# A change to a kernel

A Trainium2 kernel in raw Bass. Each change is traced through the code before it is run; then its result is given, and at the end why.

## The inputs

From the reference program:

~~~python
kernel_name = 'mk_gnn_ffn_d1_gnn_r8_1947c7'
~~~

The reference program's inputs, by name, type and shape:

~~~text
x: float32 [2500, 512]
src: int32 [40000]
dst: int32 [40000]
L0_gnn_W_e: float32 [8, 512, 64]
L0_gnn_W_r: float32 [8, 512, 64]
L0_gnn_a: float32 [8, 320]
L0_ffn_Wg: float32 [512, 8]
L0_ffn_W1: float32 [8, 512, 256]
L0_ffn_b1: float32 [8, 256]
L0_ffn_W2: float32 [8, 256, 512]
L0_ffn_b2: float32 [8, 512]
~~~

## The kernel

This version passes the check below. Parts that the changes do not touch are left out, as marked.

~~~python
from contextlib import ExitStack
import concourse.bass as bass
from concourse import mybir
F32 = mybir.dt.float32
BF16 = mybir.dt.bfloat16
I32 = mybir.dt.int32
U32 = mybir.dt.uint32
U16 = mybir.dt.uint16
ALU = mybir.AluOpType
ACT = mybir.ActivationFunctionType
AX_X = mybir.AxisListType.X
P = 128
N = 2500
F = 512
NB = -(-N // P)
TAIL = N - (NB - 1) * P
HEADS = 8
D = F // HEADS
CH = F // P
# ... lines 20 to 23 left out
GT = 4
G = Q // GT
STRIPS = 14
TG = G // STRIPS
SQ = Q // STRIPS
L = SQ * P
LC = GT * P
# ... lines 31 to 40 left out
NT = (2 * N + EXPERTS * (P - 1)) // P
STAT_ENDS = (8, 15, NB)
STAT_PARTS = (slice(0, 4), slice(4, 12), slice(12, NB))
RING, FLAT, LRING, SOON = 5, 3, 4, 1
# ... lines 45 to 47 left out
AHEAD = 6
HOME = GT * TW + F
WIDE_AT = (GT - 1) * TW
ROWS_ROOM = 2 * CH * LC * 2 + (RING - FLAT) * HOME
SLOTS = 2
HW = D + 1
def message_tile(n):
    return (G - 1 - n) * GT
def bcast(ap, axis, n):
    ap = ap.unsqueeze(axis)
    shape = list(ap.shape)
    shape[axis] = n
    return ap.to_broadcast(shape)
# ... lines 61 to 85 left out
def project_and_sort(nc, k, sem, x, src, dst, we, wr, a, table_d, both_d, he_d, local_d):
    x_sb, hrs = k["x_sb"], k["hrs"]
    XB, SB, XT, AR = 6, 6, 4, 4
    with ExitStack() as ctx:
# ... lines 90 to 93 left out
        a_all = s.sb("a_all", [P, HEADS, 4 * D])
# ... lines 95 to 107 left out
        sq = s.sb("sq", [P, SB, HEADS, D])
# ... lines 109 to 123 left out
        lo, span, odd = s.sb("pad_lo", [P, 1]), s.sb("pad_span", [P, 1]), s.sb("pad_odd", [P, 1])
# ... lines 125 to 131 left out
        spare = prod[:, :, :, :].rearrange("p c h d -> p (c h d)")
        whole, part = spare[:, 0:F].bitcast(I32), spare[:, F:2 * F].bitcast(I32)
        is_pad, whole_b = spare[:, 2 * F:3 * F], spare[:, 3 * F:3 * F + Q].bitcast(I32)
# ... lines 135 to 143 left out
        lines_made, ident_made, number_made, window_made, made = sem("lines_made"), sem("ident_made"), sem("number_made"), sem("window_made"), sem("constants_made")
# ... lines 145 to 151 left out
        loaded, tail_clear = sem("edges_loaded"), sem("tail_clear")
# ... lines 153 to 156 left out
        def on_sync(sp):
            sp.dma_start(src_i[:, :], src.rearrange("(p t) -> p t", t=EC)).then_inc(loaded, 16)
            sp.dma_start(dst_i[:, :], dst.rearrange("(p t) -> p t", t=EC)).then_inc(loaded, 16)
            load_x = lambda c: sp.dma_start(x_sb[:, 4 * c:4 * c + 4, :],
# ... lines 161 to 171 left out
            sp.dma_start(x_sb[:, 16:NB - 1, :],
                         x[2048:(NB - 1) * P, :].rearrange("(b p) f -> p b f", p=P)).then_inc(xin[4], 16)
            sp.wait_ge(tail_clear, 1)
            sp.dma_start(x_sb[0:TAIL, NB - 1, :], x[(NB - 1) * P:N, :]).then_inc(xin[4], 16)
            for half in range(2):
                for n, piece in enumerate((3, 4)):
                    sp.dma_start(k["raw_a"][half * D:(half + 1) * D, n, :],
                                 a.rearrange("(c t) f -> f c t", t=2)[piece * D:(piece + 1) * D, :, half],
                                 allow_slow_non_contiguous=True).then_inc(rawin, 16)
            for b in range(NB):
                sp.wait_ge(he_ready, b + 1)
                sp.dma_start(he_d[b * P:(b + 1) * P, :], he[:, b % 2, :]).then_inc(he_out[b % 2], 16)
# ... lines 184 to 193 left out
        def on_gpsimd(pool):
            link = Chain(made).on(pool)
# ... lines 196 to 204 left out
            pool.memset(x_sb[:, NB - 1, :], 0.0).then_inc(tail_clear, 1)
# ... lines 206 to 217 left out
            link(pool.memset(k["heads"][0:D, 30:31], 1.0))
            link(pool.memset(k["heads"][D:P, 31:32], 1.0))
# ... lines 220 to 239 left out
            for n in range(SOON):
                tg, st = ORDER[n]
                q = (st * TG + tg) * GT
                for t in range(GT):
                    wide = t == GT - 1
                    pool.indirect_dma_start(k["gd"][:, n, t * TW:HOME if wide else (t + 1) * TW], None, both_d if wide else table_d,
                                            bass.IndirectOffsetOnAxis(ap=k["target"][:, q + t:q + t + 1], axis=0)).then_inc(k["rows_in"][n], 16)
        def on_scalar(act):
            act.dma_start(a_all[:, :, 0:3 * D], a[:, 0:3 * D].partition_broadcast(P)).then_inc(ain, 16)
            act.dma_start(a_all[:, :, 3 * D:], a[:, 4 * D:].partition_broadcast(P)).then_inc(ain, 16)
            act.wait_ge(lines_made, 2)
            act.activation(root[0:1, 0:1], edge[0:1, 0:1], ACT.Sqrt).then_inc(rdone, 1)
            def tally(t):
                if t == 0:
                    act.wait_ge(loaded, 32)
# ... lines 255 to 260 left out
            def normalise(b):
# ... lines 262 to 264 left out
                act.activation(xn[:, b % 2, :], x_sb[:, b, :], ACT.Identity, bias=move[:, b:b + 1],
# ... lines 266 to 325 left out
        def on_tensor(pe):
# ... lines 327 to 333 left out
            def project_r(b):
# ... lines 335 to 337 left out
                for c in range(CH):
                    if b == 0:
                        pe.wait_ge(wrin, 16 * CH)
                    done = pe.matmul(r_ps[:, b % 2, :], xt[:, b % XT, c, :], w_r[:, c, :], start=(c == 0), stop=(c == CH - 1))
                    if c == CH - 1:
                        done.then_inc(hr_done, 1)
                    key_point(b, "r", c)
            def project_e(b):
# ... lines 346 to 349 left out
                for c in range(CH):
                    done = pe.matmul(e_ps[:, b % 2, :], xt[:, b % XT, c, :], w_e[:, c, :], start=(c == 0), stop=(c == CH - 1))
                    if c == CH - 1:
                        done.then_inc(he_done, 1)
# ... lines 354 to 403 left out
        def on_vector(dve):
# ... lines 405 to 407 left out
            def prepare(n, first):
                cols = STAT_PARTS[n]
                if first:
                    for b in range(cols.start, cols.stop):
                        if b % 4 == 0:
                            dve.wait_ge(xin[b // 4], 16 if b < 16 else 32)
                        dve.bn_stats(st[:, b, :], x_sb[:, b, :]).then_inc(stats, 1)
# ... lines 415 to 423 left out
            def weigh():
# ... lines 425 to 429 left out
                for w, piece, out in ((w4r, 2, dif[:, :, :]), (w4e, 0, lin[:, :, 0:HEADS]), (w4e, 1, lin[:, :, HEADS:])):
                    link(dve.tensor_tensor(prod[:, :, :, :], w, bcast(a_all[:, :, piece * D:(piece + 1) * D], 1, CH), ALU.mult))
# ... lines 432 to 434 left out
                link(dve.tensor_scalar(a_all[:, :, 3 * D:], a_all[:, :, 3 * D:], 0.5, None, ALU.mult))
            def finish(i):
# ... lines 437 to 439 left out
                link(dve.tensor_tensor(both, both, bcast(a_all[:, :, 3 * D:], 1, 2), ALU.mult))
# ... lines 441 to 483 left out
            def make_signs():
# ... lines 485 to 497 left out
                link(dve.tensor_tensor(lo[pads, :], span[pads, :], odd[pads, :], ALU.mult))
                link(dve.tensor_scalar(odd[pads, :], odd[pads, :], float(-TOP), float(TOP), ALU.mult, ALU.add))
                link(dve.tensor_tensor(lo[pads, :], odd[pads, :], lo[pads, :], ALU.subtract))
                link(dve.tensor_scalar(odd[pads, :], sign[pads, 0:1], -256.0, 256.0, ALU.mult, ALU.add))
                link(dve.tensor_scalar(span[pads, :], span[pads, :], float(-TOP), None, ALU.add))
            def insert_pads():
# ... lines 504 to 513 left out
                link(dve.tensor_scalar(now, now, lo[pads, :], None, ALU.add))
            link(dve.memset(key[0][:, :], float(TOP)))
            make_signs()
            dve.wait_ge(loaded, 32)
# ... lines 518 to 565 left out
            link(dve.scalar_tensor_tensor(k["target"][:, :], pad_b, float(-PAD), part_b, ALU.mult, ALU.add))
            dve.nop().then_inc(extracted, 1)
            link(dve.tensor_copy(whole, turn_in[:, :]))
            link(dve.tensor_scalar(part, whole, PAD, None, ALU.bitwise_and))
            link(dve.tensor_scalar(is_pad, part, float(PAD), None, ALU.is_equal))
            link(dve.tensor_scalar(part, whole, 12, P - 1, ALU.logical_shift_right, ALU.bitwise_and))
            dve.wait_ge(xn_ready, NB)
            link(dve.scalar_tensor_tensor(k["local_rows"][:, :], is_pad, float(P), part, ALU.mult, ALU.add))
            dve.nop().then_inc(extracted, 1)
            link(dve.tensor_scalar(part, whole, 12, None, ALU.logical_shift_right))
            link(dve.scalar_tensor_tensor(segment[:, :], part, 2.0, is_pad, ALU.mult, ALU.add))
            dve.nop().then_inc(key_out, 1)
            mark(dve.tensor_tensor(k["runs"][:, 1:F], segment[:, 1:F], segment[:, 0:F - 1], ALU.is_equal))
            split_lins()
            link(dve.tensor_scalar(k["tile_block_i"][:, :], whole_b, 19, None, ALU.logical_shift_right))
            link(dve.tensor_scalar(part_b, whole_b, 12, P - 1, ALU.logical_shift_right, ALU.bitwise_and))
            link(dve.scalar_tensor_tensor(k["local"][:, :], pad_b, float(P), part_b, ALU.mult, ALU.add))
            dve.wait_ge(key_turned, 6)
            link(dve.tensor_tensor(k["runs"][:, 0:1], segment[:, 0:1], k_ps[:, 0:1], ALU.is_equal))
            link(dve.memset(k["runs"][0:1, 0:1], 0.0))
            dve.wait_ge(k["dve_chain"].sem, k["dve_chain"].count)
            dve.nop().then_inc(extracted, 1)
        return dict(sync=on_sync, gpsimd=on_gpsimd, scalar=on_scalar, tensor=on_tensor, vector=on_vector)
def score_edges(nc, k, sem, a, table_d, both_d, local_d, he_d, early_d):
    PICK_AT, LEAD_AT = 2, 2 + TG + 1
    hrs, lins, att = k["hrs"], k["lins"], k["att"]
    raw, heads, cin = k["raw_a"], k["heads"], k["cin"]
    with ExitStack() as ctx:
        s = Space(nc, ctx)
        half = 2 * CH * LC
        ab, uv = (k["rows"][:, n * half:(n + 1) * half].rearrange("p (r c j) -> p r c j", r=2, c=CH) for n in range(2))
        gd_more = k["rows"][:, 2 * half:].rearrange("p (r w) -> p r w", w=HOME)
        home_of = lambda n: k["gd"][:, n % RING, :] if n % RING < FLAT else gd_more[:, n % RING - FLAT, :]
        rows_of = lambda n: home_of(n)[:, 0:GT * TW].rearrange("p (t w) -> p t w", w=TW)
        spread = k["spread"]
        hot = s.sb("hot_t", [P, 2, LC], BF16)
        home = k["x_sb"][:, :, :].rearrange("p b f -> p (b f)")[:, FLAT * HOME:]
        first = home[:, 0:LC]
        lin_sum = s.sb("lin_sum", [P, GT, HEADS])
        extra = s.sb("extra", [P, 2, GT, CH, 16, 2])
        spare = extra[0:1, :, :, :, :, :].rearrange("p r t c s h -> p (r t c s h)")
        hm = spare[:, 0:4 * P].rearrange("p (n c h s) -> p n c h s", n=4, c=CH, h=2)
        run = spare[:, 4 * P:6 * P].rearrange("p (n c h s) -> p n c h s", n=2, c=CH, h=2)
        al = s.sb("al", [P, L])
        pen = s.sb("pen", [P, L + 1], BF16)
        lead = s.sb("lead", [P, L], BF16)
        fw = s.sb("fw", [P, L])
        fpart = s.sb("fpart", [P, TG])
        ends = s.sb("ends", [P, 4])
        carry = s.sb("carry", [P, 2])
        gs_ps = s.ps("gs_ps", [P, 3, F])
        d_ps = s.ps("d_ps", [P, 2, LC])
        sc_ps = s.ps("sc_ps", [P, LC])
        lin_ps = s.ps("lin_ps", [P, 2, F])
        lin_row = lin_ps[:, 0, :]
        picked = sem("runs_picked")
        got, locs = k["rows_in"], k["locals_in"]
        lin_summed = sem("lin_summed")
        hots, gathered, dready, dturned = sem("hot_ready"), sem("src_rows"), sem("diff_ready"), sem("diff_turned")
        abr, ur, vr, red, extras = sem("abs_ready"), sem("u_ready"), sem("v_ready"), sem("reduced"), sem("extras_ready")
        kept = sem("strip_kept")
        early_out = [sem(f"early_out{j}") for j in range(RING)]
        ask, rows_up, cols_down = sem("carry_ask"), sem("carry_rows"), sem("carry_cols")
        shift_done, exped, att_turned, att_kept = sem("max_subtracted"), sem("exped"), sem("att_turned"), sem("att_kept")
        k.update(att_turned=att_turned, att_kept=att_kept)
        order = ORDER
        use = lambda n, t: GT * n + t + min(max(n - PICK_AT + 1, 0), TG + 1)
        def on_sync(sp):
            def keep_early(n):
                tg, st = order[n]
                lo = (st * TG + tg) * P
                sp.wait_ge(got[n % RING], 16 * GT * (n // RING + 1))
                sp.dma_start(early_d[lo:lo + P, :], home_of(n)[:, GT * TW:]).then_inc(early_out[n % RING], 16)
            for n in range(LRING, G):
                tg, st = order[n]
                sp.wait_ge(hots, n - LRING + 1)
                sp.dma_start(spread[:, n % LRING, :], local_d[st * TG + tg, :].partition_broadcast(P)).then_inc(locs[n % LRING], 16)
                keep_early(n - LRING)
            for n in range(G - LRING, G):
                keep_early(n)
            sp.wait_ge(dturned, CH * G)
            sp.wait_ge(extras, G)
            sp.wait_ge(red, G)
            for j in range(RING):
                sp.wait_ge(early_out[j], 16 * len(range(j, G, RING)))
            for n in range(AHEAD):
                lo = message_tile(n) // GT * P
                sp.dma_start(k["msg_rows"][:, n, (GT - 1) * F:], early_d[lo:lo + P, :]).then_inc(k["msg_row_loaded"][n], 16)
        def on_gpsimd(pool):
            for n in range(SOON, G):
                tg, st = order[n]
                r = n % RING
                if n >= RING:
                    pool.wait_ge(dturned, CH * (n - RING) + CH)
                    pool.wait_ge(extras, n - RING + 1)
                    pool.wait_ge(early_out[r], 16 * (n // RING))
                q = (st * TG + tg) * GT
                for t in range(GT):
                    wide = t == GT - 1
                    pool.indirect_dma_start(home_of(n)[:, t * TW:HOME if wide else (t + 1) * TW], None, both_d if wide else table_d,
                                            bass.IndirectOffsetOnAxis(ap=k["target"][:, q + t:q + t + 1], axis=0)).then_inc(got[r], 16)
            for j in range(FLAT, RING):
                pool.wait_ge(early_out[j], 16 * len(range(j, G, RING)))
            pool.wait_ge(dturned, CH * G)
            pool.wait_ge(extras, G)
            pool.wait_ge(red, G)
            for n in range(AHEAD):
                q = message_tile(n)
# ... lines 674 to 679 stand in the diff
            def one_hot(n):
                dve.wait_ge(locs[n % LRING], 16 * (n // LRING + 1))
                dve.tensor_scalar(hot[:, n % 2, :], spread[:, n % LRING, :], k["line"][:, :], None, ALU.is_equal).then_inc(hots, 1)
            def subtract(n, t):
                if t == 0:
                    dve.wait_ge(got[n % RING], 16 * GT * (n // RING + 1))
                dve.wait_ge(gathered, GT * n + t + 1)
                row = rows_of(n)[:, t, 0:F]
                dve.tensor_tensor(row, row, gs_ps[:, use(n, t) % 3, :], ALU.subtract).then_inc(dready, 1)
            def times(n, c):
                dve.wait_ge(ur, CH * n + c + 1)
                dve.tensor_tensor(uv[:, n % 2, c, :], uv[:, n % 2, c, :], ab[:, n % 2, c, :], ALU.mult).then_inc(vr, 1)
            def add_lin(n):
                tg, st = order[n]
                if tg >= 2 and st == 0:
                    dve.wait_ge(red, STRIPS * (tg - 1))
                dve.tensor_reduce(lin_sum[:, :, :], lin_ps[:, n % 2, 0:GT * 3 * HEADS].rearrange("p (t i h) -> p t h i", t=GT, i=3),
                                  AX_X, ALU.add).then_inc(lin_summed, 1)
                dve.wait_ge(lin_summed, n + 1)
                dve.tensor_tensor(extra[:, tg % 2, :, :, st, :], lin_sum[:, :, :].rearrange("p t (c h) -> p t c h", c=CH),
                                  rows_of(n)[:, :, F:TW].rearrange("p t (c h) -> p t c h", c=CH), ALU.add).then_inc(extras, 1)
            def penalties(t):
                n = t + PICK_AT
                width = LC if t < TG else 1
                dve.wait_ge(picked, t + 1)
                dve.tensor_scalar(pen[:, t * LC:t * LC + width], gs_ps[:, (use(n, 0) - 1) % 3, 0:width], -1.0, BIG,
                                  ALU.add, ALU.mult).then_inc(dready, 1)
            def lead_penalties(tg):
                lo, hi = tg * LC, (tg + 1) * LC
                if tg == 0:
                    dve.wait_ge(dready, use(TG + PICK_AT, 0))
                    mark(dve.memset(lead[:, 0:1], 0.0))
                    link(dve.tensor_tensor_scan(lead[:, 1:hi], pen[:, 1:hi], pen[:, 1:hi], 0.0, ALU.min, ALU.min))
                else:
                    link(dve.tensor_tensor_scan(lead[:, lo:hi], pen[:, lo:hi], pen[:, lo:hi], lead[:, lo - 1:lo], ALU.min, ALU.min))
                if tg == TG - 1:
                    mark(dve.tensor_tensor(ends[:, 0:1], lead[:, L - 1:L], pen[:, 0:1], ALU.add))
                    link(dve.tensor_tensor(ends[:, 2:3], lead[:, L - 1:L], pen[:, L:L + 1], ALU.add))
            def strip_scores(tg, step):
                lo, hi = tg * LC, (tg + 1) * LC
                if step == 0:
                    dve.wait_ge(kept, tg + 1)
                    link(dve.scalar_tensor_tensor(al[:, lo:hi], al[:, lo:hi], SLOPE, al[:, lo:hi], ALU.mult, ALU.max))
                if step == 1:
                    before = -BIG if tg == 0 else fw[:, lo - 1:lo]
                    link(dve.tensor_tensor_scan(fw[:, lo:hi], pen[:, lo:hi], al[:, lo:hi], before, ALU.add, ALU.max))
                if step == 2:
                    link(dve.tensor_tensor(first, al[:, lo:hi], lead[:, lo:hi], ALU.add))
                if step == 3:
                    link(dve.tensor_reduce(fpart[:, tg:tg + 1], first, AX_X, ALU.max))
            one_hot(0)
            link(dve.memset(extra[:, :, :, :, :, :], 0.0))
            inside = lambda n: 0 <= n < G
            for n in range(G + 2):
                if 0 <= n - PICK_AT <= TG:
                    penalties(n - PICK_AT)
                if n < G:
                    subtract(n, 0)
                if inside(n - 2):
                    times(n - 2, 3)
                if n < G:
# ... lines 741 to 763 left out
            dve.nop().then_inc(k["ends_counted"], 1)
            dve.tensor_reduce(k["through"][:, :], k["not_before"][:, :], AX_X, ALU.add).then_inc(k["ends_counted"], 1)
            for step in range(4):
                strip_scores(TG - 1, step)
            dve.wait_ge(k["dve_chain"].sem, k["dve_chain"].count)
            mark(dve.tensor_copy(ends[:, 1:2], fw[:, L - 1:L]))
            link(dve.tensor_reduce(ends[:, 3:4], fpart[:, :], AX_X, ALU.max))
            dve.nop().then_inc(ask, 1)
# ... lines 772 to 780 left out
            dve.nop().then_inc(ask, 1)
# ... lines 782 to 784 left out
            for tg in range(TG - 1, -1, -1):
                lo, hi = tg * LC, (tg + 1) * LC
                link(dve.scalar_tensor_tensor(fw[:, lo:hi], lead[:, lo:hi], carry[:, 0:1], fw[:, lo:hi], ALU.add, ALU.max))
                after = carry[:, 1:2] if tg == TG - 1 else fw[:, hi:hi + 1]
                link(dve.tensor_tensor_scan(fw[:, lo:hi][:, ::-1], pen[:, lo + 1:hi + 1][:, ::-1], fw[:, lo:hi][:, ::-1],
                                            after, ALU.add, ALU.max))
                dve.tensor_tensor(al[:, lo:hi], al[:, lo:hi], fw[:, lo:hi], ALU.subtract).then_inc(shift_done, 1)
        def on_tensor(pe):
# ... lines 793 to 858 left out
            pe.wait_ge(ask, 1)
# ... lines 860 to 862 left out
            pe.wait_ge(ask, 2)
# ... lines 864 to 866 left out
            for n in range(TG):
                tg = TG - 1 - n
                pe.wait_ge(exped, n + 1)
                if n >= 2:
                    pe.wait_ge(att_kept, n - 1)
                for t in range(GT):
                    lo = tg * LC + t * P
                    last = pe.transpose(d_ps[:, n % 2, t * P:(t + 1) * P], al[:, lo:lo + P], k["ident"][:, :])
                last.then_inc(att_turned, 1)
        def on_scalar(act):
# ... lines 877 to 891 left out
                    for c in range(CH):
                        weigh(n, c)
                if n >= STRIPS and n % STRIPS == 0:
                    keep(n // STRIPS - 1)
            for n in range(TG):
                tg = TG - 1 - n
                act.wait_ge(shift_done, n + 1)
                act.activation(al[:, tg * LC:(tg + 1) * LC], al[:, tg * LC:(tg + 1) * LC], ACT.Exp).then_inc(exped, 1)
                if n >= 1:
                    act.wait_ge(att_turned, n)
                    act.copy(att[:, (tg + 1) * GT:(tg + 2) * GT, :, :, :].rearrange("p t c s h -> p (t c s h)"),
                             d_ps[:, (n - 1) % 2, :]).then_inc(att_kept, 1)
            act.wait_ge(att_turned, TG)
            act.copy(att[:, 0:GT, :, :, :].rearrange("p t c s h -> p (t c s h)"), d_ps[:, (TG - 1) % 2, :]).then_inc(att_kept, 1)
        return dict(sync=on_sync, gpsimd=on_gpsimd, scalar=on_scalar, tensor=on_tensor, vector=on_vector)
def sum_messages(nc, k, sem, x, he_d, early_d, wg, xn_d):
    RING, ROWS = 4, AHEAD
    GB = 4
    LAST = STAT_ENDS[-2]
    COPIED_BY_DVE = (NB - 3, NB - 1)
    by_dve = lambda b: sum(c <= b for c in COPIED_BY_DVE)
    x_sb, acc, att = k["x_sb"], k["acc"], k["att"]
    accs = acc.rearrange("p (b h w) -> p b h w", h=HEADS, w=HW)
    st = k["st"]
    with ExitStack() as ctx:
        s = Space(nc, ctx)
        g = k["msg_rows"].rearrange("p r (t c h d) -> p r t c h d", t=GT, c=CH, h=2)
        msg = s.sb("msg", [P, RING, GT * HEADS * HW])
        msgs = msg[:, :, :].rearrange("p r (t c h w) -> p r t c h w", t=GT, c=CH, h=2)
        halves = msg[:, :, :].rearrange("p r (t j w) -> p r t j w", t=GT, j=2)
        hot = s.sb("hot", [P, RING, GT, P])
        small = k["rows"][:, ROWS * GT * F:]
        rden = small[:, 0:NB * HEADS].rearrange("p (b h) -> p b h", h=HEADS)
        mv = s.sb("mv2", [P, NB, 2])
        move = s.sb("move2", [P, NB])
        var = s.sb("var2", [P, NB])
        root = s.sb("root2", [P, NB])
        rstd = s.sb("rstd2", [P, NB])
        through_i = s.sb("tiles_through_i", [1, P], I32)
        wg_sb = small[:, NB * HEADS:NB * HEADS + CH * 32].rearrange("p (c e) -> p c e", c=CH)
        sum_parts = small[:, NB * HEADS + CH * 32:NB * HEADS + CH * 32 + 32]
        lt = hot[:, 0:2, :, :].rearrange("p r t n -> p r (t n)")
        xn = k["rows"][:, 0:NB * F].rearrange("p (b f) -> p b f", f=F)
        xt = msg[:, 0:2, 0:CH * GB * P].rearrange("p r (c n) -> p r c n", c=CH)
        m_ps = s.ps("m_ps", [P, SLOTS, 2, F])
        t_ps = s.ps("t_ps2", [P, 2, F])
        g_ps = s.ps("g_ps", [P, NB, EXPERTS])
        l_ps = m_ps[:, 0, :, :]
        half_of = lambda ap: ap.rearrange("p (j h) w -> p j (h w)", j=2)
        hots, summed = sem("m_weights_then_hots"), sem("m_tiles_summed_and_one")
        made = sem("m_made")
        got = k["msg_rows_in"]
        xback, clear = sem("x_back"), sem("x_tail_clear")
        freed, evacuated, ends, opened = sem("slot_free"), sem("block_out"), sem("ends_turned_then_ready"), sem("tile_may_be_summed")
        turns, slots, through, none, ends_counted = k["turns"], k["slots"], k["through"], k["none"], k["ends_counted"]
        att_turned, att_kept = k["att_turned"], k["att_kept"]
        rden_ready, scaled, xadd, stats = sem("rden_ready"), sem("acc_scaled"), sem("x_added"), sem("stats2")
        rready, rdone, normed, wgin, gate_made = sem("var_ready2"), sem("root_done2"), sem("norm_ready2"), sem("wg_in"), sem("gate_constants")
        xn_ready, xn_late, tp, xt_ready, gated = sem("xn_ready2"), sem("xn_late"), sem("x_turned2"), sem("xt_ready2"), sem("gated")
        scaled_act, xt_late = sem("acc_scaled_by_act"), sem("xt_ready_by_dve")
        SCALED_BY_ACT = (2, 4, 7, 9, 12, 14)
# ... lines 953 to 960 stand in the diff
        def wait_normal(eng, b):
            if b < LAST:
                eng.wait_ge(xn_ready, b + 1)
            else:
                eng.wait_ge(xn_late, b - LAST + 1)
        def on_sync(sp):
            def open_group(n):
                q = first_tile(n)
                _, turn = nc.values_load_multi_w_load_instructions(
                    turns[0:1, q:q + GT], engines=[mybir.EngineType.SP], min_val=1, max_val=NB,
                    skip_runtime_bounds_check_because="NB less a tile's block, which is below NB, in 16 bits")
                sp.wait_ge(hots, 2 * (n + 1))
                for t in range(GT - 1, -1, -1):
# ... lines 974 to 988 stand in the diff
                    rows = P if b < NB - 1 else TAIL
                    sp.dma_start(x_sb[0:rows, b, :], x[b * P:b * P + rows, :]).then_inc(xback, 16)
                if b == NB:
                    sp.wait_ge(gate_made, 1)
                    sp.dma_start(wg_sb[:, :, 0:EXPERTS], wg.rearrange("(c p) e -> p c e", p=P)).then_inc(wgin, 16)
            for b in range(0, NB, 2):
                wait_normal(sp, b + 1)
                if b + 1 >= LAST > b:
                    wait_normal(sp, b)
                lo = block_at(b + 1)
                sp.dma_start(xn_d[lo * P:(lo + 2) * P, :].rearrange("(b p) f -> p b f", p=P),
                             xn[:, lo:lo + 2, :]).then_inc(k["xn_out"], 16)
            sp.wait_ge(k["xn_out"], 16 * (NB // 2))
        def on_gpsimd(pool):
            pool.memset(wg_sb[:, :, :], 0.0).then_inc(gate_made, 1)
            pool.memset(sum_parts[:, :], 0.0).then_inc(gate_made, 1)
            pool.wait_ge(gate_made, 2)
            for c in range(CH):
# ... lines 1007 to 1017 stand in the diff
                if b in SCALED_BY_ACT:
                    continue
                if b >= FIRST:
                    pool.wait_ge(rden_ready, 2)
                row = accs[:, b, :, 0:D]
                pool.tensor_tensor(row, row, bcast(rden[:, b, :], 2, D), ALU.mult).then_inc(scaled, 1)
        def on_scalar(act):
            act.wait_ge(ends, 2)
            for o in range(NB):
                end = act.value_load(through_i[0:1, o:o + 1], min_val=1, max_val=Q + 1)
                act.wait_ge(summed, end)
                sums = m_ps[:, slot_of(o), :, 0:HEADS // 2 * HW]
                act.copy(half_of(accs[:, o, :, :]), sums).then_inc(evacuated, 1)
                if o + SLOTS < NB:
                    act.wait_ge(evacuated, o + 1)
                    act.copy(sums, none[:, :].unsqueeze(2).to_broadcast([P, 2, HEADS // 2 * HW])).then_inc(freed, 1)
            def take_root(n):
                act.wait_ge(rready, n + 1)
                cols = slice(0 if n == 0 else STAT_ENDS[n - 1], STAT_ENDS[n])
                act.activation(root[:, cols], var[:, cols], ACT.Sqrt).then_inc(rdone, 1)
            def normalise(b):
                act.wait_ge(normed, 1 + sum(b >= end for end in STAT_ENDS))
                act.activation(xn[:, block_at(b), :], x_sb[:, block_at(b), :], ACT.Identity, bias=move[:, b:b + 1],
                               scale=rstd[:, b:b + 1]).then_inc(xn_ready, 1)
            def turned(b):
                act.wait_ge(tp, b + 1)
                group, t = b // GB, b % GB
                if group >= 2 and t == 0:
                    act.wait_ge(logit, group - 1)
                act.copy(xt[:, group % 2, :, t * P:(t + 1) * P],
                         t_ps[:, b % 2, :].rearrange("p (c n) -> p c n", c=CH)).then_inc(xt_ready, 1)
            def keep(group):
                act.wait_ge(logit, group + 1)
                if group >= 2:
                    act.wait_ge(gated, group - 1)
                act.copy(lt[:, group % 2, :], l_ps[:, group % 2, :]).then_inc(kept, 1)
            act.wait_ge(rden_ready, 1)
            for b in SCALED_BY_ACT:
                for h in range(HEADS):
                    last = act.activation(accs[:, b, h, 0:D], accs[:, b, h, 0:D], ACT.Copy, scale=rden[:, b, h:h + 1])
                last.then_inc(scaled_act, 1)
            take_root(0)
            normalise(0)
            for b in range(NB):
                for n in range(1, len(STAT_ENDS)):
                    if b == STAT_ENDS[n - 1] - 2:
                        take_root(n)
                if b + 1 < LAST:
                    normalise(b + 1)
                if b not in COPIED_BY_DVE:
                    turned(b)
                if b % GB == 1 and b > GB:
                    keep(b // GB - 1)
            keep(NB // GB - 1)
        def on_vector(dve):
            link = k["dve_chain"].on(dve)
            mark = k["dve_chain"].mark
            dve.wait_ge(att_turned, TG)
            dve.wait_ge(att_kept, TG - 1)
            for o in range(SLOTS):
                dve.memset(m_ps[:, slot_of(o), :, 0:HEADS // 2 * HW], 0.0).then_inc(freed, 1)
            def weigh(n, t):
                r, tg, strip = n % RING, (G - 1 - n) % TG, (G - 1 - n) // TG
# ... lines 1081 to 1087 stand in the diff
                if n >= RING:
                    dve.wait_ge(summed, GT * (n - RING + 1) + 1)
                q = first_tile(n)
                if n < TG:
                    dve.wait_ge(att_kept, n + 1)
# ... lines 1093 to 1103 stand in the diff
                    dve.tensor_scalar(through_i[:, :], g_ps[0:1, 0:P // EXPERTS, :].rearrange("p b e -> p (b e)"), 1.0, None,
                                      ALU.add).then_inc(ends, 1)
            for n, part in enumerate((slice(0, FIRST), slice(FIRST, NB))):
                dve.wait_ge(evacuated, part.stop)
                flat = rden[:, part, :].rearrange("p b h -> p (b h)")
                link(dve.tensor_scalar(rden[:, part, :], accs[:, part, :, D], 1e-16, None, ALU.add))
                dve.reciprocal(flat, flat).then_inc(rden_ready, 1)
            dve.wait_ge(xback, 16 * NB)
            def settle(n):
                cols = slice(0 if n == 0 else STAT_ENDS[n - 1], STAT_ENDS[n])
                dve.wait_ge(rdone, n + 1)
                settle_roots(dve, link, mv[:, cols, 0], var[:, cols], root[:, cols], rstd[:, cols],
                             move[:, cols]).then_inc(normed, 1)
            begun = 0
            for b in range(NB + 1):
                if b < NB:
                    if b in SCALED_BY_ACT:
                        dve.wait_ge(scaled_act, SCALED_BY_ACT.index(b) + 1)
                    else:
                        dve.wait_ge(scaled, b + 1 - sum(c < b for c in SCALED_BY_ACT))
                    row = x_sb[:, block_at(b), :].rearrange("p (h d) -> p h d", h=HEADS)
                    dve.tensor_tensor(row, row, accs[:, b, :, 0:D], ALU.add).then_inc(xadd, 1)
                if b >= 1:
                    dve.wait_ge(xadd, b)
                    dve.bn_stats(st[:, b - 1, :], x_sb[:, block_at(b - 1), :]).then_inc(stats, 1)
                if b - 1 in STAT_ENDS:
                    settle(STAT_ENDS.index(b - 1))
                if b in STAT_ENDS:
                    n = STAT_ENDS.index(b)
                    dve.wait_ge(stats, b + begun)
                    for c in range(begun, b):
                        dve.bn_aggr(mv[:, c, :], st[:, c, :]).then_inc(stats, 1)
                    dve.wait_ge(stats, 2 * b)
                    dve.tensor_scalar(var[:, begun:b], mv[:, begun:b, 1], EPS, None, ALU.add).then_inc(rready, 1)
                    begun = b
            settle(len(STAT_ENDS) - 1)
            dve.wait_ge(normed, len(STAT_ENDS))
            for b in range(LAST, NB):
                dve.tensor_scalar(xn[:, block_at(b), :], x_sb[:, block_at(b), :], mv[:, b, 0:1], rstd[:, b:b + 1],
                                  ALU.subtract, ALU.mult).then_inc(xn_late, 1)
            for b in COPIED_BY_DVE:
                dve.wait_ge(tp, b + 1)
                dve.wait_ge(logit, b // GB - 1)
                dve.tensor_copy(xt[:, b // GB % 2, :, b % GB * P:(b % GB + 1) * P],
                                t_ps[:, b % 2, :].rearrange("p (c n) -> p c n", c=CH)).then_inc(xt_late, 1)
            dve.wait_ge(gated, NB // GB)
            dve.tensor_copy(k["logits"][:, :, :], g_ps[:, :, :])
        def on_tensor(pe):
            pe.wait_ge(ends_counted, 2)
            pe.transpose(g_ps[0:1, 0:P // EXPERTS, :].rearrange("p b e -> p (b e)"), through[:, :], k["ident"][:, :]).then_inc(ends, 1)
            pe.nop().then_inc(summed, 1)
            for n in range(G):
                r, q = n % RING, first_tile(n)
                _, slot = nc.values_load_multi_w_load_instructions(
                    slots[0:1, q:q + GT], engines=[mybir.EngineType.PE], min_val=0, max_val=SLOTS - 1,
                    skip_runtime_bounds_check_because="a tile's slot is the lowest bit of a number")
                for t in range(GT - 1, -1, -1):
                    pe.wait_ge(opened, GT * n + GT - t)
                    for j in range(2):
                        last = pe.matmul(m_ps[:, bass.ds(slot[t], 1), j, 0:HEADS // 2 * HW].rearrange("p a f -> p (a f)"),
                                         hot[:, r, t, :], halves[:, r, t, j, :], start=False, stop=True, skip_group_check=True)
# ... lines 1165 to 1199 left out
def route(nc, k, sem, w1, b1, w2, b2):
    with ExitStack() as ctx:
# ... lines 1202 to 1259 left out
        with nc.Block() as block:
# ... lines 1261 to 1270 left out
            def _(pool):
# ... lines 1272 to 1277 left out
                pool.tensor_copy(order[:, :, :], bcast(order_i[:, :], 2, 2)).then_inc(ids, 1)
# ... lines 1279 to 1321 left out
            def _(dve):
                link = k["dve_chain"].on(dve)
                mark = k["dve_chain"].mark
                ex3 = lambda v: bcast(v, 2, EXPERTS)
# ... lines 1326 to 1336 left out
                def pick(src, n):
# ... lines 1338 to 1340 left out
                    link(dve.tensor_tensor(m, m, bcast(rankw[:, :], 1, NB), ALU.mult))
# ... lines 1342 to 1360 left out
                link(dve.tensor_tensor(slot[:, :, :], slot[:, :, :], bcast(base[:, :], 2, NB), ALU.add))
# ... lines 1362 to 1366 left out
                link(dve.tensor_tensor(pos[:, :, :], pos[:, :, :], bcast(nowhere[:, :], 1, 2), ALU.add))
# ... lines 1368 to 1370 left out
                link(dve.tensor_copy(tile[:, :, :], bcast(posi[:, 2, :], 2, 2)))
                link(dve.tensor_tensor(in_tile[:, :, :, :], bcast(twos(tile_bf[:, :]), 1, 2 * NB), bcast(tile[:, :, :], 2, NT2 // 2),
                                       ALU.is_equal))
                link(dve.tensor_tensor(parts[:, 0, :, :, :], in_tile[:, :, :, :], bcast(order[:, :, :], 2, NT2 // 2), ALU.mult))
# ... lines 1375 to 1378 left out
                link(dve.tensor_copy(within[:, :, :], bcast(posi[:, 1, :], 2, 2)))
                for n in range(2):
                    cols = slice(n * NB, (n + 1) * NB)
                    dve.tensor_tensor(at_lane[:, cols, :, :], bcast(twos(lane[:, :]), 1, NB), bcast(within[:, cols, :], 2, P // 2),
                                      ALU.is_equal).then_inc(parts_then_lanes, 1)
                link(dve.tensor_tensor(cmp[:, :, :], bcast(tf[:, :], 2, EXPERTS - 1), bcast(start[:, 1:], 1, NT), ALU.is_ge))
# ... lines 1385 to 1389 left out
                link(dve.tensor_tensor(best[:, :, :], best[:, :, :], bcast(v3[:, :], 1, 2), ALU.mult))
# ... lines 1391 to 1411 left out
def experts(nc, k, sem, xn_d, pairs_d):
    R = 4
    w1, w2, b1, b2 = k["w1_sb"], k["w2_sb"], k["b1_sb"], k["b2_sb"]
    with ExitStack() as ctx:
# ... lines 1416 to 1428 left out
        got = [sem(f"tokens_in{j}") for j in range(R)]
# ... lines 1430 to 1446 left out
        def on_gpsimd(pool):
            def gather(n, r):
# ... lines 1449 to 1455 left out
                pool.indirect_dma_start(xr[:, r, :], None, xn_d,
                                        bass.IndirectOffsetOnAxis(ap=where, axis=0)).then_inc(got[r], 16)
            def scatter(n, r, i):
# ... lines 1459 to 1464 left out
                pool.indirect_dma_start(pairs_d, bass.IndirectOffsetOnAxis(ap=pair[:, r:r + 1], axis=0),
# ... lines 1466 to 1483 left out
        def on_tensor(pe):
            def turn(n, r, i):
                j = r % 2
                pe.wait_ge(got[r], 16 * i + 16)
# ... lines 1488 to 1575 left out
def combine(nc, k, sem, y_out, depth, pairs_d, out):
    x_sb, high = k["x_sb"], k["high_rows"]
    G, AHEAD_BLOCKS, PAIR = 4, 6, 2
# ... lines 1579 to 1585 left out
    def low(b, to):
        over, lo = (over_w1, 0) if b < IN_W1 else (over_w2, IN_W1)
        return over[:, (b - lo) * F:(to - lo) * F].rearrange("p (b f) -> p b f", f=F)
# ... lines 1589 to 1599 left out
    def on_sync(sp):
# ... lines 1601 to 1606 left out
        done = [[sp.value_load(k["tiles_done"][0:1, c, r:r + 1], min_val=16, max_val=16 * len(range(r, NT, depth)))
                 for r in range(depth)] for c in range(2)]
        def tiles_stored(c):
            for r in range(depth):
                sp.wait_ge(y_out[r], done[c][r])
# ... lines 1612 to 1621 left out
        for b in range(0, NB, PAIR):
# ... lines 1623 to 1626 left out
            if b + PAIR < NB:
                sp.dma_start(out[b * P:(b + PAIR) * P, :].rearrange("(b p) f -> p b f", p=P),
                             x_sb[:, b:b + PAIR, :]).then_inc(stored, 16)
            else:
                sp.dma_start(out[b * P:(b + 1) * P, :], x_sb[:, b, :]).then_inc(stored, 16)
                sp.dma_start(out[(NB - 1) * P:N, :], x_sb[0:TAIL, NB - 1, :]).then_inc(stored, 16)
# ... lines 1633 to 1635 left out
    def on_scalar(act):
# ... lines 1637 to 1639 left out
        for i, b in enumerate(TENSOR):
            act.wait_ge(weighed, i + 1)
            act.copy(x_sb[:, b, :], o_ps[:, i % 2, :]).then_inc(kept, 1)
    def on_tensor(pe):
        pe.wait_ge(kept, DIAGS)
        pe.wait_ge(low_in, lows_landed(len(PARTS)))
        for i, b in enumerate(TENSOR):
            if i >= 2:
                pe.wait_ge(kept, DIAGS + i - 1)
            pe.matmul(o_ps[:, i % 2, :], k["ident"][:, :], x_sb[:, b, :], start=True, stop=False)
# ... lines 1650 to 1652 left out
    def add(dve, rows, c, b):
        dve.scalar_tensor_tensor(x_sb[part(b), b, :], rows[part(b), :], k["share"][part(b), c, b:b + 1],
                                 x_sb[part(b), b, :], ALU.mult, ALU.add).then_inc(added, 1)
# ... lines 1656 to 1668 left out
def kernel_body(nc, x, src, dst, we, wr, a, wg, w1, b1, w2, b2, out):
    dram = lambda name, shape, dt: nc.dram_tensor(name, shape, dt, kind="Internal").ap()
    table_d = dram("table_d", [NB * P, TW], F32)
    both_d = dram("both_d", [NB * P, TW + F], F32)
    he_d = dram("he_d", [NB * P, F], F32)
    local_d = dram("local_d", [G, LC], BF16)
    early_d = dram("early_d", [G * P, F], F32)
    xn_d = dram("xn_d", [NB * P, F], F32)
    pairs_d = dram("pairs_d", [(2 * NB + NT) * P, F], F32)
    with ExitStack() as ctx:
        s = Space(nc, ctx)
        sem = lambda name: ctx.enter_context(nc.semaphore(name))
        k = dict(
            ident=s.sb("ident", [P, P]), ident_bf=s.sb("ident_bf", [P, P], BF16),
            iota=s.sb("iota", [P, P]),
            line=s.sb("line", [P, 1]), st=s.sb("st_x", [P, NB, 6]), x_sb=s.sb("x_sb", [P, NB, F]),
            logits=s.sb("logits", [P, NB, EXPERTS]),
        )
        k["dve_chain"] = Chain(sem("dve_chain"))
        k["xn_out"] = sem("xn_out")
        with ExitStack() as graph:
            e = Space(nc, graph)
            room = e.sb("room", [P, NB * 3 * F // 2])
            k.update(
# ... lines 1693 to 1698 left out
            k["msg_rows"] = k["rows"][:, 0:AHEAD * GT * F].rearrange("p (r w) -> p r w", r=AHEAD)
            k["msg_rows_in"] = [sem(f"m_rows_in{r}") for r in range(AHEAD)]
            k["msg_row_loaded"] = [sem(f"m_row_loaded{r}") for r in range(AHEAD)]
            with ExitStack() as scoring:
                e = Space(nc, scoring)
                k.update(
# ... lines 1705 to 1710 left out
                    ends_counted=sem("turns_then_ends_counted"),
                )
                flat = k["x_sb"][:, :, :].rearrange("p b f -> p (b f)")
                rows_end = FLAT * HOME
                k["gd"] = flat[:, 0:rows_end].rearrange("p (r w) -> p r w", r=FLAT)
# ... lines 1716 to 1721 left out
                k["rows_in"], k["locals_in"] = [sem(f"rows_in{j}") for j in range(RING)], [sem(f"locals_in{j}") for j in range(LRING)]
                sort_on = project_and_sort(nc, k, sem, x, src, dst, we, wr, a, table_d, both_d, he_d, local_d)
                score_on = score_edges(nc, k, sem, a, table_d, both_d, local_d, he_d, early_d)
                messages_on = sum_messages(nc, k, sem, x, he_d, early_d, wg, xn_d)
# ... lines 1726 to 1755 left out
        with ExitStack() as ffn:
            w = Space(nc, ffn)
            k.update(
# ... lines 1759 to 1764 left out
            k.update(share_diag=w.sb("share_diag", [P, 4, 2, P]), o_ps=w.ps("o_ps", [P, 2, F]))
# ... lines 1766 to 1787 left out
_OUTS = [((N, F), 'float32')]
def kernel(**inputs):
# ... lines 1790 to 1804 left out
    got = tuple(r.results[0][f"out_{i}_dram"] for i in range(len(_OUTS)))
    return got[0]
~~~

## The check

Each version is built for the chip and then run in the instruction-level simulator with its race detector on. The run must end, and the outputs must be finite and agree with the reference within bounds. A version can fail by a data race, a semaphore race, a deadlock, NaN or inf, wrong values, a read of memory that it has not written, or a refusal by the build. The simulator fills memory that was never written with NaN and refuses most reads of bytes that still belong to an earlier tile. The race detector takes semaphore waits and drains, with what follows from them, as order. Queue order serves between TensorE's matmuls and transposes, except in the row-tile case below; on another engine it does not order a compute instruction's write after an earlier compute instruction's read, whatever the distance. It also counts as data races, when nothing orders them, two engines on one PSUM bank and 32-partition quadrant, reads included; two matmuls from different row tiles of one tiling mode into one bank and quadrant; and two Pool instructions in which different Q7 cores both read or both write the same 16 partitions, the cores being counted from each operand's start partition. A wait on an engine's compute instruction covers its earlier compute instructions. Most reads of SBUF or PSUM bytes last written under another tensor's name are refused, padding included.

## Change 1, to the kernel above

~~~diff
--- before.py
+++ after.py
@@ -674,6 +674,8 @@
                 for t in range(GT - 1):
                     pool.indirect_dma_start(k["msg_rows"][:, n, t * F:(t + 1) * F], None, he_d,
                                             bass.IndirectOffsetOnAxis(ap=k["target"][:, q + t:q + t + 1], axis=0)).then_inc(k["msg_rows_in"][n], 16)
+            for j in range(FLAT):
+                pool.wait_ge(early_out[j], 16 * len(range(j, G, RING)))
         def on_vector(dve):
             link = k["dve_chain"].on(dve)
             mark = k["dve_chain"].mark
@@ -953,8 +955,23 @@
         logit, kept = sem("logit_parts_done"), sem("logit_parts_kept")
         first_tile = message_tile
         loaded = k["msg_row_loaded"]
-        rows_landed = lambda n: 16 * (GT - 1) * (n // ROWS + 1)
-        row_loaded = lambda n: 16 * (n // ROWS + 1)
+        spare = x_sb[:, :, :].rearrange("p (r t) (c h d) -> p r t c h d", t=GT, c=CH, h=2)
+        SPARE = NB // GT
+        FIXED = ROWS + SPARE
+        def home(n):
+            if n < ROWS:
+                return n
+            return n - ROWS if n < FIXED else (n - SPARE) % ROWS
+        def times_used(n):
+            if n < FIXED:
+                return 1 + n // ROWS
+            return 1 + (n - SPARE) // ROWS + (home(n) < SPARE)
+        def place(n):
+            return spare[:, home(n)] if ROWS <= n < FIXED else g[:, home(n)]
+        def lodger(n):
+            return n - FIXED if n < FIXED + ROWS else n - ROWS
+        rows_landed = lambda n: 16 * (GT - 1) * times_used(n)
+        row_loaded = lambda n: 16 * times_used(n)
         slot_of = lambda o: (o + 1) % SLOTS
         block_at = lambda i: NB - 1 - i
         FIRST = NB - SLOTS
@@ -974,15 +991,23 @@
                     sp.wait_ge(made, GT * n + GT - t)
                     sp.wait_ge(freed, turn[t])
                     sp.nop().then_inc(opened, 1)
-            sp.wait_ge(ends_counted, 1)
+            def load_row(n):
+                lo = first_tile(n) // GT * P
+                sp.dma_start(place(n)[:, GT - 1, :, :, :].rearrange("p c h d -> p (c h d)"),
+                             early_d[lo:lo + P, :]).then_inc(loaded[home(n)], 16)
+            sp.wait_ge(ends_counted, 2)
+            for n in range(ROWS, FIXED):
+                sp.wait_ge(loaded[home(n)], row_loaded(home(n)))
+                load_row(n)
             for done in range(G):
                 open_group(done)
-                n = done + ROWS
-                if n >= G:
-                    continue
-                r, lo = n % ROWS, first_tile(n) // GT * P
-                sp.dma_start(g[:, r, GT - 1, :, :, :].rearrange("p c h d -> p (c h d)"), early_d[lo:lo + P, :]).then_inc(loaded[r], 16)
-                b = n - 2 * AHEAD
+                if done < ROWS:
+                    if done < SPARE:
+                        sp.wait_ge(loaded[done], row_loaded(ROWS + done))
+                    load_row(done + FIXED)
+                elif FIXED <= done < G - ROWS:
+                    load_row(done + ROWS)
+                b = done - ROWS
                 if 0 <= b < NB:
                     if b == NB - 1:
                         sp.wait_ge(clear, 1)
@@ -1007,11 +1032,17 @@
                 pool.affine_select(out=sum_parts[:, :], in_=sum_parts[:, :], compare_op=ALU.not_equal, fill=1.0,
                                    base=-32 * c, pattern=[[-1, 32]], channel_multiplier=1).then_inc(gate_made, 1)
                 pool.wait_ge(gate_made, c + 3)
-            for n in range(AHEAD, G):
-                r, q = n % ROWS, first_tile(n)
+            pool.wait_ge(ends_counted, 2)
+            for n in range(ROWS, G):
+                r, q = home(n), first_tile(n)
+                if n < FIXED:
+                    pool.wait_ge(got[r], rows_landed(r))
+                elif n < FIXED + ROWS and r < SPARE:
+                    pool.wait_ge(got[r], rows_landed(ROWS + r))
                 for t in range(GT - 2, -1, -1):
-                    pool.wait_ge(made, GT * (n - ROWS) + GT - t)
-                    pool.indirect_dma_start(g[:, r, t, :, :, :].rearrange("p c h d -> p (c h d)"), None, he_d,
+                    if n >= FIXED:
+                        pool.wait_ge(made, GT * lodger(n) + GT - t)
+                    pool.indirect_dma_start(place(n)[:, t, :, :, :].rearrange("p c h d -> p (c h d)"), None, he_d,
                                             bass.IndirectOffsetOnAxis(ap=k["target"][:, q + t:q + t + 1], axis=0)).then_inc(got[r], 16)
             pool.wait_ge(rden_ready, 1)
             for b in range(NB):
@@ -1081,7 +1112,7 @@
                 weight = att[:, tg * GT + t, :, strip, :]
                 if 0 < GT * n + GT - 1 - t < GT * (AHEAD + 2):
                     dve.wait_ge(made, GT * n + GT - 1 - t)
-                dve.tensor_tensor(msgs[:, r, t, :, :, 0:D], g[:, n % ROWS, t, :, :, :], bcast(weight, 3, D),
+                dve.tensor_tensor(msgs[:, r, t, :, :, 0:D], place(n)[:, t, :, :, :], bcast(weight, 3, D),
                                   ALU.mult).then_inc(made, 1)
             for n in range(G):
                 r, tg, strip = n % RING, (G - 1 - n) % TG, (G - 1 - n) // TG
@@ -1093,11 +1124,11 @@
                 dve.tensor_tensor(hot[:, r, :, :], bcast(k["iota"][:, :], 1, GT), bcast(k["local"][:, q:q + GT], 2, P),
                                   ALU.is_equal).then_inc(hots, 1)
                 dve.tensor_copy(msgs[:, r, :, :, :, D], att[:, tg * GT:(tg + 1) * GT, :, strip, :]).then_inc(hots, 1)
-                dve.wait_ge(got[n % ROWS], rows_landed(n))
-                dve.wait_ge(loaded[n % ROWS], row_loaded(n))
+                dve.wait_ge(got[home(n)], rows_landed(n))
+                dve.wait_ge(loaded[home(n)], row_loaded(n))
                 for t in range(GT - 1, -1, -1):
                     weigh(n, t)
-                if n == 1:
+                if n == FIXED:
                     dve.memset(x_sb[:, NB - 1, :], 0.0).then_inc(clear, 1)
                 if n == 0:
                     dve.wait_ge(ends, 1)
~~~

### Trace

1. The hunks in order.
- Score phase, Pool: waits on `early_out[0..2]` are added at the end.
- Setup: `spare`, a view of all of `x_sb`, plus `SPARE`, `FIXED`, `home`, `times_used`, `place`, `lodger`; `rows_landed` and `row_loaded` are redefined.
- SP: the wait goes from `ends_counted` 1 to 2; `load_row` fills groups 6..10 early and later groups on a new schedule; x reload index is `b = done - ROWS`.
- Pool: waits `ends_counted` 2; gathers 6..10 go into `x_sb`; later ones wait on `lodger`.
- DVE: `weigh` reads `place(n)`; waits use `home(n)`; the tail memset moves from `n == 1` to `n == FIXED`.

2. Numbers. NB = 20 (19 full blocks and a tail of 68). ROWS = AHEAD = 6, SPARE = 20 // 4 = 5, FIXED = 11. `x_sb` has 20 blocks of 512 columns, 10240 per partition, and the rearrange gives 5 × 4 × 512, so spare r covers blocks 4r..4r+3. `extra` is the sum of `lin_sum` (8 heads) and columns `F:TW`, so TW = 520, HOME = 4·520 + 512 = 2592, FLAT·HOME = 7776. G depends on Q, which stands in lines left out.

3. Homes. Groups 0..5 use `g` 0..5, groups 6..10 use spare 0..4, group 11 gives (11−5)%6 = 0, 16 gives 5, 17 gives 0. `lodger(11)` = 0, `lodger(16)` = 5, `lodger(17)` = 11: each is the previous occupant of that `g` row. The mapping agrees with itself.

4. Counts. Semaphore 0 serves groups 0, 6, 11, 17. `times_used` gives 1, 2, 1+1+1 = 3, 1+2+1 = 4. Semaphore 5 serves 5, 16, 22: 1, 1+1+0 = 2, then 3. `rows_landed(11)` = 144 and three sets of three gathers yield 144. SP loads 11..16 at done 0..5, none at 6..10, then 17 at done 11 by `load_row(done + ROWS)`. No group is missed or doubled.

5. Can two in-flight transfers fill one count? Pool waits `got[r]` at `rows_landed(r)` before group 6+r, and at `rows_landed(ROWS + r)` before 11+r. SP does likewise with `loaded`. After that the `made` waits imply the DVE has already waited for the previous fill. This closes.

6. Deadlock? Groups 6..10 need `ends_counted` 2, which the DVE posts in the score phase without needing these loads. `load_row(11)` needs `made` 4, from group 0 only. No cycle appears.

7. Who still owns `x_sb` when the early fills begin? Columns 0..7775 are the score rings. The Pool waits `dturned`, `extras`, `red` and now `early_out[0..2]`; SP waits all of them before its own tail. Those columns are free on both queues.

8. Columns from 7776 on: `home = ...[:, FLAT * HOME:]` and `first = home[:, 0:LC]`, so `first` is 7776..8287, in block 15 (7680..8191) and block 16 (8192..8703). It is used by the DVE in `strip_scores`: step 2 writes `link(dve.tensor_tensor(first, ...))`, step 3 reads it in `tensor_reduce(fpart..., first, ...)`.

The printed DVE order is `dve.nop().then_inc(k["ends_counted"], 1)`, then `tensor_reduce(k["through"]...).then_inc(k["ends_counted"], 1)`, and only afterwards `for step in range(4): strip_scores(TG - 1, step)`. So the last write and read of `first` come after the increment that takes `ends_counted` to 2.

9. Which new accesses meet it? Block 15 is spare 3, t = 3: `load_row(9)` on SP writes it. Block 16 is spare 4, t = 0: the Pool gather for n = 10 writes it. SP's waits in this phase before `load_row(9)` are `ends_counted` 2 and `loaded[0..3]` at 16, the latter for early loads issued in the score phase. Pool's waits before group 10 are `ends_counted` 2, `got[0..4]` at 48, and `gate_made`. None follows from `strip_scores(TG - 1, 2)` or step 3: `ask`, `shift_done`, `exped`, `att_turned` and `made` are all absent for n < FIXED (`if n >= FIXED:` guards `made`). A DMA write and a DVE write and read share the bytes with no order between them.

Did the old code have this? Its first writes into `x_sb` by DMA came after `open_group(6)`, hence `made` 28, long after the DVE had passed the score phase. The change removed that cover. A barrier between phases would close this; lines 1726 to 1755 are left out, though the cross-phase waits on `att_turned` and `ends_counted` point to one continuous stream per engine.

10. The moved memset, independent of that. `dve.memset(x_sb[:, NB - 1, :], 0.0)` at n = 11 overwrites block 19, which is spare 4, t = 3, read by `weigh(10, 3)`, the 41st `made`. Same engine, a write after an earlier read: queue order does not serve here. Waits between them: the `made` wait applies only below index 4·8 = 32; index 40 has none. `summed` at n = 11 is 4·8+1 = 33, so the PE has done group 7 and `made` 32 is implied. `got[0]` and `loaded[0]` for group 11 go back to `made` 4. `att_kept` applies for n < TG only. Nothing reaches `made` 41, so this pair too is unordered.

11. x reload: at done, `open_group(done)` has waited `made` 4(done+1). Block b goes in at done = b + 6, and its spare reader is group 6 + b//4 ≤ done. Block 19 waits `clear`. These close on `sp.wait_ge(made, GT * n + GT - t)`.

12. Legality: the DVE reads SBUF fp32 through a five-dim view split as `g` was; DMA targets are whole 512-column blocks. No space is added.

13. Weighing. Two unordered pairs stand: SP and Pool fills of blocks 15 and 16 against the last use of `first`, and the DVE memset of block 19 against `weigh(10, 3)`. The first is met earlier and could also damage `fpart` or a message row, but the detector should report it as a race before outputs are compared. The second stands even if a barrier hid the first. The forecast is a data race.

Verdict before the run: it fails with a data race (chance of passing: 4 in 100).

### Result

The version failed with a data race.

~~~text
RaceCondition: Single-core race (core 0)
WRITE(x_sb) without proper synchronization with prior op READ(x_sb) which is DVE instruction #1425, but this WRITE is only synchronized with DVE instructions through #1421. The current op is SDMA packets on HWDGE queue of SP (qSPDynamicHW) engines 0,1,2,3,4,5,6,7,8,9,10,11,12,13,14,15 (#238 on engine 0).
Prior Instruction I-30145 : DVE TensorReduce wait:S[dve_chain]>=433 out=[dt.float32@fpart_set+5:[[6, 128], [1, 1]]] in=[dt.float32@x_sb_set+7776:[[10240, 128], [1, 512]]] op=AluOpType.max axis=AxisListType.X  update:S[dve_chain]++1
Current Instruction I-493 :  SP DMACopy wait:S[m_row_loaded3]>=16 out=[dt.float32@x_sb_set+7680:[[10240, 128], [1, 512]]] in=[dt.float32@early_d_set+4849664:[[512, 128], [1, 512]]] queue=qSPDynamicHW mode=Copy oob_is_err=True cce_op=AluOpType.bypass single_packet=False ant_dge_precooked=True  update:S[m_row_loaded3]+=16
~~~

## Trying a fix

Steps 8 and 9 found it: DVE #1425 is step 3's read of `first` at 7776, the 7680 write is `load_row(9)`, and #1421 is likely the `through` reduction. SP and Pool need `ask`, posted after that read. Step 10's memset also needs `made` 44.

~~~diff
--- before.py
+++ after.py
@@ -628,5 +628,5 @@
         ask, rows_up, cols_down = sem("carry_ask"), sem("carry_rows"), sem("carry_cols")
         shift_done, exped, att_turned, att_kept = sem("max_subtracted"), sem("exped"), sem("att_turned"), sem("att_kept")
-        k.update(att_turned=att_turned, att_kept=att_kept)
+        k.update(att_turned=att_turned, att_kept=att_kept, ask=ask)
         order = ORDER
         use = lambda n, t: GT * n + t + min(max(n - PICK_AT + 1, 0), TG + 1)
@@ -997,4 +997,5 @@
                              early_d[lo:lo + P, :]).then_inc(loaded[home(n)], 16)
             sp.wait_ge(ends_counted, 2)
+            sp.wait_ge(k["ask"], 1)
             for n in range(ROWS, FIXED):
                 sp.wait_ge(loaded[home(n)], row_loaded(home(n)))
@@ -1034,4 +1035,5 @@
                 pool.wait_ge(gate_made, c + 3)
             pool.wait_ge(ends_counted, 2)
+            pool.wait_ge(k["ask"], 1)
             for n in range(ROWS, G):
                 r, q = home(n), first_tile(n)
@@ -1130,4 +1132,5 @@
                     weigh(n, t)
                 if n == FIXED:
+                    dve.wait_ge(made, GT * FIXED)
                     dve.memset(x_sb[:, NB - 1, :], 0.0).then_inc(clear, 1)
                 if n == 0:
~~~

The DVE posts `ask` only after waiting on `dve_chain`, so both queues start behind the last use of `first`. Its second increment follows the first on the DVE, and nothing printed before `ask` needs the new fills, so no deadlock is expected. `made` 44 puts `weigh(10, 3)` before the memset. The remaining risk is another live view of `x_sb` in the left-out lines, or a wait there that the early fills upset. A pass is likely. Chance of passing: 80 in 100.

The patched version passed the check.

The pass confirms that `ask` orders the early fills behind the scratch use. The memset wait was not tested alone, and the patched version was not run on a chip. "also needs `made` 44" overstates it: `weigh(10, 3)` posts increment 41. The patch cures the fault and keeps the early fills, but blocks clear of `first` now wait too. The kept `ends_counted` waits are redundant. That #1421 is the `through` reduction is an inference: steps 0 to 3 give four instructions after it, but `Chain` is not printed.

## Why change 1 failed

The deciding rule is the check's: a wait on an engine's compute instruction covers that instruction and its earlier compute instructions, not later ones. Before the change, `open_group(6)` and its `made` 28, all later DVE work, stood before SP's first reload.

On a chip harm is possible: by the Trainium skill's big-picture page, unsynchronised access to the same memory is a real hazard, so the reduce may take message data as scores (not run).

The trace in hindsight. The forecast of a data race was right. Steps 8 and 9 decided it, and they hold.

Step 9 left open a barrier in left-out lines; the message settles that none orders this pair. G, left open in step 2, follows from the message: 4849664 / 512 = 9472 = 74 · 128, and G - 1 - 9 = 74 gives G = 84.

Step 10's second pair, the memset of block 19 against `weigh(10, 3)`, appears in no message and was not run alone. The patched version waits for `made` at `GT * FIXED`, which is 44 and covers increment 41. The order of two DVE instructions is a checker rule there; harm on a chip is unclear.

To carry over. When a change starts DMA fills earlier into a buffer that a previous phase borrows as scratch, find by column range the last access of every scratch view that the fills overlap, and check that the awaited increment is posted by that access or ordered after its completion, not merely near the end of the phase.
